# A change to a kernel

A Trainium2 kernel in raw Bass. Each change is traced through the code before it is run; then its result is given, and at the end why.

## The inputs

From the reference program:

~~~python
kernel_name = 'mk_conv_seq_d2_conv_nchw128_r2_e094ff'
~~~

The reference program's inputs, by name, type and shape:

~~~text
x: float32 [32, 64, 56, 56]
L0_conv_w1: float32 [64, 64, 3, 3]
L0_conv_gamma1: float32 [64]
L0_conv_beta1: float32 [64]
L0_conv_w2: float32 [64, 64, 3, 3]
L0_conv_gamma2: float32 [64]
L0_conv_beta2: float32 [64]
L1_conv_a: float32 [64]
L1_conv_b: float32 [64]
L1_conv_alpha_table: float32 [32, 8]
L1_conv_mix: float32 [64, 8]
L1_conv_id_gain: float32 [64]
L1_conv_bias: float32 [64]
~~~

## The kernel

This version passes the check below.

~~~python
from contextlib import ExitStack
import concourse.bass as bass
from concourse import mybir
F32 = mybir.dt.float32
F16 = mybir.dt.float16
BF16 = mybir.dt.bfloat16
ALU = mybir.AluOpType
ACT = mybir.ActivationFunctionType
AX = mybir.AxisListType
N, C, H, W = 32, 64, 56, 56
P = 2 * C
PAIRS = N // 2
PX = H * W
HP, WP = H + 2, W + 2
TAPS = 9
ROWS = 8
TILE = ROWS * W
TILES = H // ROWS
BANK = 512
EPS = 1e-5
SPLIT = 64.0
K = 32
R = 8
CHUNK = PX // 2
CHUNKS = 2 * PAIRS
SUB = CHUNK // 4
MASKS = K // 2
PER_TABLE = MASKS // 4
SIGN_MASKS = (13, 14, 15)
MASKS_VECTOR = MASKS - len(SIGN_MASKS)
MADE = (0, 2, 1, 3)
SHIFT = 192.0
ROUND4 = 1.5 * 2.0 ** 25
GAMMA1, BETA1, GAMMA2, BETA2, SP_A, SP_B, ID_GAIN, BIAS, N_PAR = range(9)
(BN1_S, BN1_B, BN2_S, BN2_B, U_S, U_B, I_B, KAP, NKAP, KAP3, KAP2, NKAP2, C_R4, C_M1, C_1,
 N_CST) = range(16)
def wait_past(eng, sem, count):
    if not isinstance(count, int) or count > 0:
        eng.wait_ge(sem, count)
def made_before(r, q, by_scalar):
    order = [rr + 4 * qq for rr in range(4) for qq in range(PER_TABLE)]
    upto = order[:PER_TABLE * r + q + 1]
    return sum((m in SIGN_MASKS) == by_scalar for m in upto)
def in_front(eng, value):
    number = value if not hasattr(value, "offset") else value.offset * 4
    if not isinstance(number, int):
        eng.to_reg(number)
    return value
def apart(eng, started, *counts):
    if not isinstance(counts[0], int):
        for count in counts:
            in_front(eng, count)
        eng.wait_ge(started, 1)
def convolutions(nc, sem, keep, wts, par_dram, mix_t, alpha_t, x, y1, y2):
    with ExitStack() as ctx:
        def sb(name, shape, dt=F32):
            return ctx.enter_context(nc.sbuf_tensor(name, shape, dt))
        xin = [sb(f"xin{b}", [P, PX]) for b in range(2)]
        split = [[sb(f"split{b}{i}", [P, HP * WP], F16) for i in range(2)] for b in range(2)]
        yout = [sb(f"yout{b}", [P, PX]) for b in range(2)]
        stats = sb("stats", [P, PAIRS * TILES, 6])
        mv = sb("mv", [P, 2])
        mean2 = sb("mean2", [P, 2])
        tmp = sb("tmp", [P, 8])
        raw = [sb(f"w_raw{n}", [P, TAPS * C]) for n in range(2)]
        below = [sb(f"w_below{n}", [P, TAPS * C]) for n in range(2)]
        signs = [sb(f"w_signs{n}", [P, TAPS * C]) for n in range(2)]
        row_scale = sb("row_scale", [P, 2])
        mix_sb = sb("mix_sb", [R, P])
        alpha_sb = sb("alpha_sb", [R, K])
        ident2 = sb("ident2", [P, C])
        ctl = sb("ctl", [P, K + 4])
        step = sb("step", [P, K])
        dsel = sb("dsel", [P, MASKS])
        dhi16 = sb("dhi16", [P, MASKS], F16)
        dhi = sb("dhi", [P, MASKS])
        dlo = sb("dlo", [P, MASKS])
        amax = sb("amax", [P, 2])
        halved = sb("halved", [P, 2])
        acc = ctx.enter_context(nc.psum_tensor("acc", [P, TILES, BANK], F32))
        ps_small = ctx.enter_context(nc.psum_tensor("ps_small", [P, BANK], F32))
        par, cst, avg, thr = keep["par"], keep["cst"], keep["avg"], keep["thr"]
        w_loaded = [sem(f"w_loaded{n}") for n in range(2)]
        small_loaded = sem("small_loaded")
        loaded = [sem(f"x_loaded{b}") for b in range(2)]
        stored = [sem(f"y_stored{b}") for b in range(2)]
        w_chain = sem("w_chain")
        w_ready = sem("first_weights_ready")
        second_weights_ready = sem("second_weights_ready")
        pool_chain = sem("pool_chain")
        averaging_ready = sem("averaging_ready")
        table_ready = sem("table_ready")
        steps_ready = sem("steps_ready")
        chain = sem("table_chain")
        borders_clear = sem("borders_clear")
        normed = sem("normed")
        hi_done = sem("hi_done")
        lo_done = sem("lo_done")
        tile_done = sem("tile_done")
        evacuated = sem("evacuated")
        counted = sem("counted")
        tail = sem("bn_chain")
        stats_ready = sem("stats_ready")
        mean_ready = sem("mean_ready")
        var_ready = sem("var_ready")
        root_ready = sem("root_ready")
        bn_ready = sem("bn_ready")
        block = ctx.enter_context(nc.Block())
        half_rounds = PAIRS // 2
        def inner(t):
            return t[:, :].rearrange("p (h w) -> p h w", h=HP)[:, 1:H + 1, 1:W + 1]
        def rows(t):
            return t[:, :].rearrange("p (h w) -> p h w", h=H)
        def rounds(eng, conv, body):
            first, last = conv * half_rounds, (conv + 1) * half_rounds - 1
            body(first, first)
            with eng.Fori(first + 1, last) as i:
                body(i, None)
            body(last, last)
        def is_last(n):
            return n in (half_rounds - 1, 2 * half_rounds - 1)
        @block.sync
        def _(sp):
            for half in range(2):
                sp.dma_start(raw[0][half * C:(half + 1) * C, :], wts[0]).then_inc(w_loaded[0], 16)
            for b in range(2):
                sp.dma_start(xin[b][:, :], x[b]).then_inc(loaded[b], 16)
            for half in range(2):
                sp.dma_start(raw[1][half * C:(half + 1) * C, :], wts[1]).then_inc(w_loaded[1], 16)
                sp.dma_start(par[half * C:(half + 1) * C, :], par_dram).then_inc(small_loaded, 16)
                sp.dma_start(mix_sb[:, half * C:(half + 1) * C], mix_t).then_inc(small_loaded, 16)
            sp.dma_start(alpha_sb[:, :], alpha_t).then_inc(small_loaded, 16)
            def body(i, n, src, dst, base):
                for b in range(2):
                    g = 2 * i + b
                    if not is_last(n):
                        following = in_front(sp, src[g + 2 - base])
                        sp.wait_ge(lo_done, 2 * g + 2)
                        sp.dma_start(xin[b][:, :], following).then_inc(loaded[b], 16)
                    place = in_front(sp, dst[g - base])
                    sp.wait_ge(evacuated, 2 * g + 2)
                    sp.dma_start(place, yout[b][:, :]).then_inc(stored[b], 16)
                    if n == half_rounds - 1:
                        sp.wait_ge(lo_done, 2 * g + 2)
                        sp.wait_ge(stored[b], 16)
                        sp.dma_start(xin[b][:, :], y1[b]).then_inc(loaded[b], 16)
            rounds(sp, 0, lambda i, n: body(i, n, x, y1, 0))
            for b in range(2):
                sp.wait_ge(stored[b], 16 * half_rounds)
            rounds(sp, 1, lambda i, n: body(i, n, y1, y2, PAIRS))
            for b in range(2):
                px = slice(b * CHUNK, (b + 1) * CHUNK)
                sp.wait_ge(stored[b], 32 * half_rounds)
                if b == 0:
                    sp.wait_ge(stored[1], 32 * half_rounds - 16)
                sp.dma_start(keep["zbuf"][b][:, :], y2[0][:, px]).then_inc(keep["yx_loaded"][b], 16)
                sp.dma_start(keep["lin"][b][:, :], x[0][:, px]).then_inc(keep["yx_loaded"][b], 16)
        @block.gpsimd
        def _(pool):
            done = [0]
            def link(ins):
                done[0] += 1
                ins.then_inc(pool_chain, 1)
                pool.wait_ge(pool_chain, done[0])
            link(pool.memset(avg[:, :], 0.0))
            for base in (0, -C, C):
                link(pool.affine_select(out=avg[:, :], in_=avg[:, :], compare_op=ALU.not_equal, fill=0.5,
                                        base=base, pattern=[[-1, P]], channel_multiplier=1))
            pool.memset(tmp[:, 7:8], 0.0).then_inc(averaging_ready, 1)
            link(pool.memset(ident2[:, :], 0.0))
            for base in (0, -C):
                link(pool.affine_select(out=ident2[:, :], in_=ident2[:, :], compare_op=ALU.not_equal, fill=1.0,
                                        base=base, pattern=[[-1, C]], channel_multiplier=1))
            for c, value in ((C_R4, ROUND4), (C_M1, -1.0), (C_1, 1.0)):
                link(pool.memset(cst[:, c:c + 1], value))
            for m in range(MASKS):
                for half in range(2):
                    value = SHIFT + m + half * MASKS
                    own = slice(half * C, (half + 1) * C)
                    link(pool.memset(thr[own, m:m + 1], 0.5 - value if m in SIGN_MASKS else value))
            pool.wait_ge(w_loaded[1], 32)
            link(pool.tensor_scalar(below[1][:, :], raw[1][:, :], 0.0, None, ALU.is_lt))
            link(pool.tensor_scalar(signs[1][:, :], raw[1][:, :], 0.0, None, ALU.is_gt))
            link(pool.tensor_tensor(signs[1][:, :], signs[1][:, :], below[1][:, :], ALU.subtract))
            pool.wait_ge(w_ready, 1)
            for part in range(2):
                pool.tensor_scalar(keep["w"][1][part][:, :], signs[1][:, :], row_scale[:, part:part + 1],
                                   None, ALU.mult).then_inc(second_weights_ready, 1)
            pool.wait_ge(steps_ready, 1)
            for m in range(MASKS):
                for part, d in enumerate((dhi, dlo)):
                    link(pool.tensor_scalar(keep["diag"][part][:, m, :], ident2[:, :], d[:, m:m + 1], None,
                                            ALU.mult))
        @block.scalar
        def _(act):
            def hi_parts(g, b, i, conv):
                act.wait_ge(loaded[b], 16 * i + 16)
                if conv == 1:
                    act.activation(xin[b][:, :], xin[b][:, :], ACT.Relu, bias=cst[:, BN1_B:BN1_B + 1],
                                   scale=cst[:, BN1_S:BN1_S + 1]).then_inc(normed, 1)
                    act.wait_ge(normed, g + 1 - PAIRS)
                if isinstance(g, int) and g < 2:
                    act.wait_ge(borders_clear, 4)
                else:
                    act.wait_ge(tile_done, TILES * (g - 1))
                for img in range(2):
                    half = slice(img * C, (img + 1) * C)
                    act.activation(inner(split[b][img])[half], rows(xin[b])[half], ACT.Identity,
                                   scale=1.0 / SPLIT).then_inc(hi_done, 1)
            def evacuate(g, b, i):
                wait_past(act, stored[b], 16 * i)
                wait_past(act, counted, TILES * (g - 1))
                for part, (lo, hi) in enumerate(((0, 4), (4, TILES))):
                    act.wait_ge(tile_done, TILES * g + hi)
                    act.activation(yout[b][:, lo * TILE:hi * TILE].rearrange("p (t x) -> p t x", x=TILE),
                                   acc[:, lo:hi, 0:TILE], ACT.Copy).then_inc(evacuated, 1)
            def convolve(conv):
                start = conv * half_rounds
                hi_parts(2 * start, 0, start, conv)
                def body(i, n):
                    hi_parts(2 * i + 1, 1, i, conv)
                    evacuate(2 * i, 0, i)
                    if not is_last(n):
                        hi_parts(2 * i + 2, 0, i + 1, conv)
                    evacuate(2 * i + 1, 1, i)
                rounds(act, conv, body)
                act.wait_ge(var_ready, conv + 1)
                act.activation(tmp[:, 2:3], tmp[:, 1:2], ACT.Sqrt).then_inc(root_ready, 1)
                act.wait_ge(bn_ready, conv + 1)
            convolve(0)
            convolve(1)
        @block.vector
        def _(dve):
            count = {w_chain: 0, chain: 0, tail: 0}
            def link(ins, of):
                count[of] += 1
                ins.then_inc(of, 1)
                dve.wait_ge(of, count[of])
            for part in range(2):
                link(dve.memset(row_scale[part * C:(part + 1) * C, part:part + 1], SPLIT), w_chain)
                link(dve.memset(row_scale[part * C:(part + 1) * C, 1 - part:2 - part], 1.0), w_chain)
            for img in range(2):
                dve.memset(split[0][img][:, :].bitcast(F32), 0.0).then_inc(borders_clear, 1)
            dve.wait_ge(w_loaded[0], 32)
            link(dve.tensor_scalar(below[0][:, :], raw[0][:, :], 0.0, None, ALU.is_lt), w_chain)
            link(dve.scalar_tensor_tensor(out=signs[0][:, :], in0=raw[0][:, :], scalar=0.0, in1=below[0][:, :],
                                          op0=ALU.is_gt, op1=ALU.subtract), w_chain)
            for part in range(2):
                link(dve.tensor_scalar(keep["w"][0][part][:, :], signs[0][:, :], row_scale[:, part:part + 1],
                                       None, ALU.mult), w_chain)
            for img in range(2):
                ins = dve.memset(split[1][img][:, :].bitcast(F32), 0.0).then_inc(borders_clear, 1)
            dve.wait_ge(borders_clear, 4)
            dve.memset(tmp[:, 6:7], 0.0).then_inc(w_ready, 1)
            def lo_parts(g, b):
                for img in range(2):
                    dve.wait_ge(hi_done, 2 * g + img + 1)
                    half = slice(img * C, (img + 1) * C)
                    other = slice((1 - img) * C, (2 - img) * C)
                    dve.scalar_tensor_tensor(out=inner(split[b][img])[other], in0=inner(split[b][img])[half],
                                             scalar=-SPLIT, in1=rows(xin[b])[half], op0=ALU.mult,
                                             op1=ALU.add).then_inc(lo_done, 1)
            def take_stats(g, b, base):
                for t in range(TILES):
                    dve.wait_ge(evacuated, 2 * g + 1 + (t >= 4))
                    dve.bn_stats(stats[:, bass.ds(TILES * (g - base) + t, 1), :],
                                 yout[b][:, t * TILE:(t + 1) * TILE]).then_inc(counted, 1)
            def tables():
                dve.wait_ge(table_ready, 1)
                link(dve.tensor_copy(ctl[:, 2:K + 2], ps_small[:, 0:K]), chain)
                for to, at in ((0, 2), (1, 2), (K + 2, K + 1), (K + 3, K + 1)):
                    link(dve.tensor_copy(ctl[:, to:to + 1], ctl[:, at:at + 1]), chain)
                link(dve.tensor_reduce(amax[:, 0:1], ctl[:, :], AX.X, ALU.max, apply_absolute_value=True), chain)
                link(dve.tensor_scalar(amax[:, 0:1], amax[:, 0:1], 1e-30, None, ALU.max), chain)
                link(dve.reciprocal(amax[:, 1:2], amax[:, 0:1]), chain)
                link(dve.tensor_scalar(ctl[:, :], ctl[:, :], amax[:, 1:2], None, ALU.mult), chain)
                link(dve.tensor_copy(keep["first"][:, :], ctl[:, 0:4]), chain)
                link(dve.tensor_tensor(step[:, :], ctl[:, 4:K + 4], ctl[:, 0:K], ALU.subtract), chain)
                for m in SIGN_MASKS:
                    first = keep["first"][:, m % 4:m % 4 + 1]
                    for k in (m, m + MASKS):
                        link(dve.tensor_scalar(step[:, k:k + 1], step[:, k:k + 1], 0.5, None, ALU.mult), chain)
                        link(dve.tensor_tensor(first, first, step[:, k:k + 1], ALU.add), chain)
                link(dve.tensor_copy(dsel[0:C, :], step[0:C, 0:MASKS]), chain)
                link(dve.tensor_copy(dsel[C:P, :], step[C:P, MASKS:K]), chain)
                link(dve.tensor_copy(dhi16[:, :], dsel[:, :]), chain)
                link(dve.tensor_copy(dhi[:, :], dhi16[:, :]), chain)
                dve.tensor_tensor(dlo[:, :], dsel[:, :], dhi[:, :], ALU.subtract).then_inc(steps_ready, 1)
                half_k = (K - 1) / 2
                def col(c):
                    return cst[:, c:c + 1]
                link(dve.tensor_scalar(col(U_S), par[:, SP_A:SP_A + 1], half_k, None, ALU.mult), chain)
                link(dve.tensor_scalar(col(U_B), par[:, SP_B:SP_B + 1], 1.0, half_k, ALU.add, ALU.mult), chain)
                link(dve.tensor_scalar(col(I_B), col(U_B), SHIFT - 0.5, None, ALU.add), chain)
                for c, f in ((KAP, 1 / 6), (NKAP, -1 / 6), (KAP3, 1 / 2), (KAP2, 1 / 3), (NKAP2, -1 / 3)):
                    link(dve.tensor_scalar(col(c), amax[:, 0:1], f, None, ALU.mult), chain)
            def norm(conv, s, gamma):
                dve.wait_ge(counted, (conv + 1) * PAIRS * TILES)
                dve.bn_aggr(mv[:, :], stats[:, :, :]).then_inc(stats_ready, 1)
                dve.wait_ge(mean_ready, conv + 1)
                link(dve.tensor_copy(mean2[:, :], ps_small[:, 64:66]), tail)
                link(dve.tensor_tensor(tmp[:, 0:1], mv[:, 0:1], mean2[:, 0:1], ALU.subtract), tail)
                link(dve.tensor_tensor(tmp[:, 0:1], tmp[:, 0:1], tmp[:, 0:1], ALU.mult), tail)
                link(dve.tensor_scalar(tmp[:, 0:1], tmp[:, 0:1], EPS, None, ALU.add), tail)
                dve.tensor_tensor(tmp[:, 1:2], tmp[:, 0:1], mean2[:, 1:2], ALU.add).then_inc(var_ready, 1)
                dve.wait_ge(root_ready, conv + 1)
                root, r, t = tmp[:, 2:3], tmp[:, 3:4], tmp[:, 4:5]
                link(dve.reciprocal(r, root), tail)
                link(dve.tensor_tensor(t, r, r, ALU.mult), tail)
                link(dve.tensor_tensor(t, t, tmp[:, 1:2], ALU.mult), tail)
                link(dve.tensor_scalar(t, t, -0.5, 1.5, ALU.mult, ALU.add), tail)
                link(dve.tensor_tensor(r, r, t, ALU.mult), tail)
                scale, bias = cst[:, s:s + 1], cst[:, s + 1:s + 2]
                link(dve.tensor_tensor(scale, r, par[:, gamma:gamma + 1], ALU.mult), tail)
                link(dve.tensor_tensor(t, mean2[:, 0:1], scale, ALU.mult), tail)
                dve.tensor_tensor(bias, par[:, gamma + 1:gamma + 2], t, ALU.subtract).then_inc(bn_ready, 1)
            for conv, (s, gamma) in enumerate(((BN1_S, GAMMA1), (BN2_S, GAMMA2))):
                base = conv * PAIRS
                lo_parts(base, 0)
                def body(i, n):
                    lo_parts(2 * i + 1, 1)
                    take_stats(2 * i, 0, base)
                    if not is_last(n):
                        lo_parts(2 * i + 2, 0)
                    take_stats(2 * i + 1, 1, base)
                    if n == 0:
                        tables()
                rounds(dve, conv, body)
                norm(conv, s, gamma)
        @block.tensor
        def _(pe):
            def conv_pair(g, b, weights):
                for img in range(2):
                    pe.wait_ge(lo_done, 2 * g + img + 1)
                for t in range(TILES):
                    wait_past(pe, evacuated, 2 * (g - 1) + 1 + (t >= 4))
                    for tap in range(TAPS):
                        dy, dx = divmod(tap, 3)
                        for img in range(2):
                            src_rows = split[b][img][:, :].rearrange("p (h w) -> p h w", h=HP)
                            mm = pe.matmul(acc[img * C:(img + 1) * C, t, 0:TILE],
                                           weights[img][:, tap * C:(tap + 1) * C],
                                           src_rows[:, t * ROWS + dy:t * ROWS + dy + ROWS, dx:dx + W],
                                           start=(tap == 0), stop=(tap == TAPS - 1))
                    mm.then_inc(tile_done, 1)
            pe.wait_ge(w_ready, 1)
            for conv in range(2):
                def body(i, n):
                    for b in range(2):
                        conv_pair(2 * i + b, b, keep["w"][conv])
                    if n == 0:
                        pe.wait_ge(small_loaded, 5 * 16)
                        pe.matmul(ps_small[:, 0:K], mix_sb[:, :], alpha_sb[:, :], start=True,
                                  stop=True).then_inc(table_ready, 1)
                rounds(pe, conv, body)
                pe.wait_ge(stats_ready, conv + 1)
                if conv == 0:
                    pe.wait_ge(averaging_ready, 1)
                    pe.wait_ge(second_weights_ready, 2)
                pe.matmul(ps_small[:, 64:66], avg[:, :], mv[:, :], start=True, stop=True).then_inc(mean_ready, 1)
def spline(nc, sem, keep, y2, x, out):
    with ExitStack() as ctx:
        def sb(name, shape, dt=F32):
            return ctx.enter_context(nc.sbuf_tensor(name, shape, dt))
        zbuf = keep["zbuf"]
        lin = keep["lin"]
        cell = [sb(f"cell{b}", [P, CHUNK], BF16) for b in range(2)]
        cell2 = [sb(f"cell2{b}", [P, 2, CHUNK], BF16) for b in range(2)]
        wgt = [[sb(f"wgt{b}{r}", [P, CHUNK]) for r in range(4)] for b in range(2)]
        mask = [[sb(f"mask{s}{q}", [P, 2, CHUNK], BF16) for q in range(PER_TABLE)] for s in range(2)]
        u = sb("u", [P, CHUNK])
        dist = sb("dist", [P, CHUNK])
        gabs = sb("gabs", [P, CHUNK])
        gsq = [sb(f"gsq{b}", [P, CHUNK]) for b in range(2)]
        godd = sb("godd", [P, CHUNK])
        hodd = [sb(f"hodd{b}", [P, CHUNK]) for b in range(2)]
        hsq = sb("hsq", [P, CHUNK])
        tab = [ctx.enter_context(nc.psum_tensor(f"tab{s}", [P, 4, BANK], F32)) for s in range(2)]
        cst, par, thr, first_ctl = keep["cst"], keep["par"], keep["thr"], keep["first"]
        loaded = keep["yx_loaded"]
        copied = [sem(f"cell_copied{b}") for b in range(2)]
        stored = [sem(f"out_stored{b}") for b in range(2)]
        sum_ready = sem("sum_ready")
        scaled = sem("bn2_scaled")
        x_added = [sem(f"x_added{b}") for b in range(2)]
        z_ready = sem("z_ready")
        u_ready = sem("u_ready")
        cell_ready = sem("cell_ready")
        lin_ready = sem("lin_ready")
        clamped = sem("clamped")
        round_ready = sem("round_ready")
        dist_ready = sem("dist_ready")
        sign_ready = sem("sign_ready")
        abs_ready = sem("abs_ready")
        gabs_ready = sem("gabs_ready")
        g_ready = sem("g_ready")
        hsq_ready = sem("hsq_ready")
        h_ready = sem("h_ready")
        odd_ready = sem("odd_ready")
        hodd_ready = sem("hodd_ready")
        even_ready = sem("even_ready")
        f_ready = sem("f_ready")
        hprod_ready = sem("hprod_ready")
        w_ready = sem("w_ready")
        mask_ready = sem("mask_ready")
        sign_mask_ready = sem("sign_mask_ready")
        tab_ready = sem("tab_ready")
        prod_ready = sem("prod_ready")
        added = sem("added")
        scaled_h = sem("scaled_h")
        started = sem("pool_started")
        ones_spare = sb("ones_spare", [P, 1])
        block = ctx.enter_context(nc.Block())
        def cc(c):
            return cst[:, c:c + 1]
        def quarters(t):
            return t[:, :].rearrange("p (q x) -> p q x", q=4)
        def rounds(eng, body, prologue=None):
            def both(j, n):
                for h in range(2):
                    body(j, h, n)
            both(0, 0)
            with eng.Fori(1, PAIRS - 2) as j:
                both(j, None)
            both(PAIRS - 2, PAIRS - 2)
            both(PAIRS - 1, PAIRS - 1)
        def exists(n, h, ahead):
            return n is None or 0 <= 2 * n + h + ahead < CHUNKS
        @block.sync
        def _(sp):
            def part(t, j, b):
                return in_front(sp, t[j][:, b * CHUNK:(b + 1) * CHUNK])
            def load(j, b):
                sp.dma_start(zbuf[b][:, :], part(y2, j, b)).then_inc(loaded[b], 16)
            def spread(c, b):
                made = in_front(sp, MASKS_VECTOR * (c - 1))
                made_signs = in_front(sp, len(SIGN_MASKS) * (c - 1))
                sp.wait_ge(cell_ready, c + 1)
                wait_past(sp, mask_ready, made)
                wait_past(sp, sign_mask_ready, made_signs)
                for img in range(2):
                    for half in range(2):
                        sp.dma_start(cell2[b][half * C:(half + 1) * C, img, :],
                                     cell[b][img * C:(img + 1) * C, :]).then_inc(copied[b], 16)
            spread(0, 0)
            spread(1, 1)
            sp.wait_ge(lin_ready, 1)
            load(1, 0)
            def body(j, h, n):
                c = 2 * j + h
                if exists(n, h, -1):
                    place = part(out, j - 1 + h, 1 - h)
                    sp.wait_ge(added, 64 * c)
                    sp.dma_start(place, lin[1 - h][:, :]).then_inc(stored[1 - h], 16)
                if exists(n, h, 2):
                    spread(c + 2, h)
                if exists(n, h, 3):
                    part(y2, j + 1 + h, 1 - h)
                    sp.wait_ge(lin_ready, c + 2)
                    load(j + 1 + h, 1 - h)
            rounds(sp, body)
            sp.wait_ge(added, 64 * CHUNKS)
            sp.dma_start(out[PAIRS - 1][:, CHUNK:PX], lin[1][:, :]).then_inc(stored[1], 16)
            for b in range(2):
                sp.wait_ge(stored[b], 16 * PAIRS)
        @block.scalar
        def _(act):
            def scale(c, j, b):
                act.wait_ge(loaded[b], 32 + 16 * j)
                act.activation(zbuf[b][:, :], zbuf[b][:, :], ACT.Identity, bias=cc(BN2_B),
                               scale=cc(BN2_S)).then_inc(scaled, 1)
            def begin(c, j, b):
                act.wait_ge(z_ready, c + 1)
                wait_past(act, copied[b], 64 * j)
                act.activation(cell[b][:, :], zbuf[b][:, :], ACT.Identity, bias=cc(I_B),
                               scale=cc(U_S)).then_inc(cell_ready, 1)
                wait_past(act, g_ready, 2 * c)
                act.activation(u[:, :], zbuf[b][:, :], ACT.Identity, bias=cc(U_B),
                               scale=cc(U_S)).then_inc(u_ready, 1)
            def nearest(c):
                act.wait_ge(clamped, c + 1)
                act.activation(dist[:, :], u[:, :], ACT.Identity, bias=cc(C_R4)).then_inc(round_ready, 1)
            def shapes(c, b):
                act.wait_ge(dist_ready, c + 1)
                act.activation(u[:, :], dist[:, :], ACT.Abs).then_inc(abs_ready, 1)
                act.wait_ge(abs_ready, c + 1)
                wait_past(act, w_ready, 4 * c - 2)
                act.activation(gabs[:, :], u[:, :], ACT.Abs, bias=cc(C_M1)).then_inc(gabs_ready, 1)
                act.activation(hodd[b][:, :], dist[:, :], ACT.Sign).then_inc(sign_ready, 1)
                act.wait_ge(gabs_ready, c + 1)
                act.activation(hsq[:, :], gabs[:, :], ACT.Square, bias=cc(C_1), scale=-1.0).then_inc(h_ready, 1)
                act.activation(gsq[b][:, :], u[:, :], ACT.Square, bias=cc(C_M1)).then_inc(g_ready, 1)
                act.activation(godd[:, :], u[:, :], ACT.Identity, bias=cc(NKAP),
                               scale=cc(KAP)).then_inc(g_ready, 1)
            def sign_masks(c, j, b, r):
                for q in range(PER_TABLE):
                    m = r + 4 * q
                    if m in SIGN_MASKS:
                        act.wait_ge(copied[b], 64 * j + 64)
                        wait_past(act, tab_ready, 4 * c + r - 1)
                        act.activation(mask[r % 2][q][:, :, :], cell2[b][:, :, :], ACT.Sign,
                                       bias=thr[:, m:m + 1]).then_inc(sign_mask_ready, 1)
            def linear(c, j, b):
                wait_past(act, stored[b], 16 * j)
                act.activation(lin[b][:, :], zbuf[b][:, :], ACT.Identity, bias=par[:, BIAS:BIAS + 1],
                               scale=par[:, ID_GAIN:ID_GAIN + 1]).then_inc(lin_ready, 1)
            begin(0, 0, 0)
            nearest(0)
            shapes(0, 0)
            begin(1, 0, 1)
            linear(0, 0, 0)
            def body(j, h, n):
                c = 2 * j + h
                sign_masks(c, j, h, 0)
                if exists(n, h, 1):
                    nearest(c + 1)
                sign_masks(c, j, h, 1)
                if exists(n, h, 2):
                    scale(c + 2, j + 1, h)
                if exists(n, h, 1):
                    shapes(c + 1, 1 - h)
                sign_masks(c, j, h, 2)
                sign_masks(c, j, h, 3)
                if exists(n, h, 2):
                    begin(c + 2, j + 1, h)
                if exists(n, h, 1):
                    linear(c + 1, j + h, 1 - h)
            rounds(act, body)
        @block.vector
        def _(dve):
            def first_input(b):
                dve.wait_ge(loaded[b], 32)
                dve.scalar_tensor_tensor(out=zbuf[b][:, :], in0=zbuf[b][:, :], scalar=cc(BN2_S), in1=lin[b][:, :],
                                         op0=ALU.mult, op1=ALU.add).then_inc(sum_ready, 1)
                dve.wait_ge(sum_ready, b + 1)
                dve.tensor_scalar(zbuf[b][:, :], zbuf[b][:, :], cc(BN2_B), 0.0, ALU.add,
                                  ALU.max).then_inc(z_ready, 1)
            def relu(j, b):
                dve.wait_ge(x_added[b], 16 * j)
                dve.tensor_scalar(zbuf[b][:, :], zbuf[b][:, :], 0.0, None, ALU.max).then_inc(z_ready, 1)
            def clamp_u(c):
                dve.wait_ge(u_ready, c + 1)
                dve.tensor_scalar(u[:, :], u[:, :], -1.0, float(K), ALU.max, ALU.min).then_inc(clamped, 1)
            def distance(c):
                dve.wait_ge(round_ready, c + 1)
                dve.scalar_tensor_tensor(out=dist[:, :], in0=dist[:, :], scalar=cc(C_R4), in1=u[:, :],
                                         op0=ALU.subtract, op1=ALU.subtract).then_inc(dist_ready, 1)
            def odd_part(c, b):
                dve.wait_ge(sign_ready, c + 1)
                dve.scalar_tensor_tensor(out=hodd[b][:, :], in0=gabs[:, :], scalar=-1.0, in1=hodd[b][:, :],
                                         op0=ALU.add, op1=ALU.mult).then_inc(hodd_ready, 1)
            def odd_even(c, b):
                dve.wait_ge(g_ready, 2 * c + 2)
                dve.scalar_tensor_tensor(out=godd[:, :], in0=gsq[b][:, :], scalar=-3.0, in1=godd[:, :],
                                         op0=ALU.add, op1=ALU.mult).then_inc(odd_ready, 1)
                dve.wait_ge(odd_ready, c + 1)
                dve.scalar_tensor_tensor(out=gsq[b][:, :], in0=gabs[:, :], scalar=-1.5, in1=gsq[b][:, :],
                                         op0=ALU.add, op1=ALU.mult).then_inc(even_ready, 1)
            def masks(c, j, b, r):
                if r == 0:
                    dve.wait_ge(copied[b], 64 * j + 64)
                wait_past(dve, tab_ready, 4 * c + r - 1)
                for q in range(PER_TABLE):
                    m = r + 4 * q
                    if m in SIGN_MASKS:
                        continue
                    dve.tensor_scalar(mask[r % 2][q][:, :, :], cell2[b][:, :, :], thr[:, m:m + 1], None,
                                      ALU.is_ge).then_inc(mask_ready, 1)
            def product(c, b, r):
                dve.wait_ge(tab_ready, 4 * c + r + 1)
                dve.wait_ge(w_ready, 4 * c + 1 + MADE.index(r))
                dve.scalar_tensor_tensor(out=quarters(wgt[b][r]), in0=tab[r % 2][:, :, 0:SUB],
                                         scalar=first_ctl[:, r:r + 1], in1=quarters(wgt[b][r]),
                                         op0=ALU.add, op1=ALU.mult).then_inc(prod_ready, 1)
            first_input(0)
            clamp_u(0)
            distance(0)
            odd_part(0, 0)
            odd_even(0, 0)
            first_input(1)
            def body(j, h, n):
                c = 2 * j + h
                ahead = exists(n, h, 1)
                masks(c, j, h, 0)
                if ahead:
                    clamp_u(c + 1)
                if exists(n, h, -1):
                    product(c - 1, 1 - h, 3)
                masks(c, j, h, 1)
                if ahead:
                    distance(c + 1)
                product(c, h, 0)
                masks(c, j, h, 2)
                if ahead:
                    odd_part(c + 1, 1 - h)
                if exists(n, h, 2):
                    relu(j + 1, h)
                product(c, h, 1)
                masks(c, j, h, 3)
                if ahead:
                    odd_even(c + 1, 1 - h)
                product(c, h, 2)
            rounds(dve, body)
            product(CHUNKS - 1, 1, 3)
        @block.gpsimd
        def _(pool):
            pool.memset(ones_spare[:, :], 1.0).then_inc(started, 1)
            def add_product(c, b, r):
                apart(pool, started, c + 1, 64 * c + 16 * r, 4 * c + r + 1)
                if r == 0:
                    pool.wait_ge(lin_ready, c + 1)
                wait_past(pool, added, 64 * c + 16 * r)
                pool.wait_ge(prod_ready, 4 * c + r + 1)
                pool.dma_start(lin[b][:, :], wgt[b][r][:, :], accum_op=ALU.add).then_inc(added, 16)
            def add_x(c, j, b):
                pool.wait_ge(scaled, c - 1)
                pool.dma_start(zbuf[b][:, :], x[j][:, b * CHUNK:(b + 1) * CHUNK], accum_op=ALU.add).then_inc(x_added[b], 16)
            def odd_product(c, b):
                apart(pool, started, c + 1)
                pool.wait_ge(h_ready, c + 1)
                pool.tensor_scalar(hsq[:, :], hsq[:, :], cc(NKAP), cc(KAP3), ALU.mult, ALU.add).then_inc(scaled_h, 1)
                pool.wait_ge(scaled_h, c + 1)
                pool.wait_ge(hodd_ready, c + 1)
                pool.tensor_tensor(hodd[b][:, :], hsq[:, :], hodd[b][:, :], ALU.mult).then_inc(hprod_ready, 1)
            def even_part(c, b):
                apart(pool, started, c + 1)
                pool.wait_ge(even_ready, c + 1)
                pool.tensor_scalar(gabs[:, :], gsq[b][:, :], cc(NKAP2), cc(KAP), ALU.mult,
                                   ALU.add).then_inc(f_ready, 1)
                pool.wait_ge(f_ready, 2 * c + 1)
            def even_part_of_odd(c, b):
                pool.tensor_scalar(gsq[b][:, :], gsq[b][:, :], cc(KAP2), cc(KAP2), ALU.mult,
                                   ALU.add).then_inc(f_ready, 1)
                pool.wait_ge(f_ready, 2 * c + 2)
                pool.wait_ge(hprod_ready, c + 1)
            def weight(c, b, r):
                even, odd = (gsq[b], hodd[b]) if r % 2 else (gabs, godd)
                pool.tensor_tensor(wgt[b][r][:, :], even[:, :], odd[:, :],
                                   ALU.add if r >= 2 else ALU.subtract).then_inc(w_ready, 1)
            odd_product(0, 0)
            even_part(0, 0)
            weight(0, 0, 0)
            weight(0, 0, 2)
            def body(j, h, n):
                c = 2 * j + h
                if exists(n, h, -1):
                    add_product(c - 1, 1 - h, 2)
                even_part_of_odd(c, h)
                weight(c, h, 1)
                if exists(n, h, -1):
                    add_product(c - 1, 1 - h, 3)
                weight(c, h, 3)
                if exists(n, h, 2):
                    add_x(c + 2, j + 1, h)
                add_product(c, h, 0)
                if exists(n, h, 1):
                    odd_product(c + 1, 1 - h)
                    even_part(c + 1, 1 - h)
                    weight(c + 1, 1 - h, 0)
                add_product(c, h, 1)
                if exists(n, h, 1):
                    weight(c + 1, 1 - h, 2)
            rounds(pool, body)
            add_product(CHUNKS - 1, 1, 2)
            add_product(CHUNKS - 1, 1, 3)
        @block.tensor
        def _(pe):
            def table(c, r):
                wait_past(pe, prod_ready, 4 * c + r - 1)
                for q in range(PER_TABLE):
                    m = r + 4 * q
                    if m in SIGN_MASKS:
                        pe.wait_ge(sign_mask_ready, len(SIGN_MASKS) * c + made_before(r, q, True))
                    else:
                        pe.wait_ge(mask_ready, MASKS_VECTOR * c + made_before(r, q, False))
                    for sub in range(4):
                        for part in range(2):
                            for img in range(2):
                                mm = pe.matmul(tab[r % 2][img * C:(img + 1) * C, sub, 0:SUB],
                                               keep["diag"][part][:, m, :],
                                               mask[r % 2][q][:, img, sub * SUB:(sub + 1) * SUB],
                                               start=(q == 0 and part == 0),
                                               stop=(q == PER_TABLE - 1 and part == 1))
                mm.then_inc(tab_ready, 1)
            def body(j, h, n):
                for r in range(4):
                    table(2 * j + h, r)
            rounds(pe, body)
def build(nc, x, w1, w2, par_dram, mix_t, alpha_t, out):
    y1 = nc.dram_tensor("y1_scratch", (PAIRS, P, PX), F32).ap()
    y2 = nc.dram_tensor("y2_scratch", (PAIRS, P, PX), F32).ap()
    x_pairs = x.rearrange("(j a) c h w -> j (a c) (h w)", a=2)
    out_pairs = out.rearrange("(j a) c h w -> j (a c) (h w)", a=2)
    with ExitStack() as ctx:
        def sb(name, shape, dt=F32):
            return ctx.enter_context(nc.sbuf_tensor(name, shape, dt))
        def sem(name):
            return ctx.enter_context(nc.semaphore(name))
        keep = {
            "par": sb("par_sb", [P, N_PAR]),
            "cst": sb("cst", [P, N_CST]),
            "avg": sb("avg", [P, P]),
            "thr": sb("thr", [P, MASKS]),
            "first": sb("first", [P, 4]),
            "w": [[sb(f"w{n}_{i}", [P, TAPS * C], F16) for i in range(2)] for n in range(2)],
            "zbuf": [sb(f"zbuf{b}", [P, CHUNK]) for b in range(2)],
            "lin": [sb(f"lin{b}", [P, CHUNK]) for b in range(2)],
            "yx_loaded": [sem(f"yx_loaded{b}") for b in range(2)],
            "diag": [sb(f"diag{i}", [P, MASKS, C], F16) for i in range(2)],
        }
        convolutions(nc, sem, keep, (w1, w2), par_dram, mix_t, alpha_t, x_pairs, y1, y2)
        spline(nc, sem, keep, y2, x_pairs, out_pairs)
def kernel(x, L0_conv_w1, L0_conv_gamma1, L0_conv_beta1, L0_conv_w2, L0_conv_gamma2, L0_conv_beta2,
           L1_conv_a, L1_conv_b, L1_conv_alpha_table, L1_conv_mix, L1_conv_id_gain, L1_conv_bias):
    import numpy as np
    import concourse.bacc as bacc
    from concourse.bass_utils import run_bass_kernel_spmd
    arrays = {
        "x": np.ascontiguousarray(x),
        "w1": np.ascontiguousarray(np.asarray(L0_conv_w1).transpose(1, 2, 3, 0).reshape(C, TAPS * C)),
        "w2": np.ascontiguousarray(np.asarray(L0_conv_w2).transpose(1, 2, 3, 0).reshape(C, TAPS * C)),
        "par": np.stack([np.asarray(v) for v in (L0_conv_gamma1, L0_conv_beta1, L0_conv_gamma2, L0_conv_beta2,
                                                 L1_conv_a, L1_conv_b, L1_conv_id_gain, L1_conv_bias)], axis=1),
        "mix_t": np.ascontiguousarray(np.asarray(L1_conv_mix).T),
        "alpha_t": np.ascontiguousarray(np.asarray(L1_conv_alpha_table).T),
    }
    nc = bacc.Bacc("TRN2", target_bir_lowering=False, num_devices=1)
    args = [nc.dram_tensor("in_" + name, a.shape, F32, kind="ExternalInput").ap() for name, a in arrays.items()]
    out = nc.dram_tensor("out", (N, C, H, W), F32, kind="ExternalOutput").ap()
    build(nc, *args, out)
    result = run_bass_kernel_spmd(nc, [{"in_" + name: a for name, a in arrays.items()}], core_ids=[0])
    return result.results[0]["out"]
~~~

## The check

Each version is built for the chip and then run in the instruction-level simulator with its race detector on. The run must end, and the outputs must be finite and agree with the reference within bounds. A version can fail by a data race, a semaphore race, a deadlock, NaN or inf, wrong values, a read of memory that it has not written, or a refusal by the build. The simulator fills memory that was never written with NaN and refuses most reads of bytes that still belong to an earlier tile.

## Change 1, to the kernel above

~~~diff
--- before.py
+++ after.py
@@ -443,21 +443,18 @@
                         sp.dma_start(cell2[b][half * C:(half + 1) * C, img, :],
                                      cell[b][img * C:(img + 1) * C, :]).then_inc(copied[b], 16)
             spread(0, 0)
-            spread(1, 1)
-            sp.wait_ge(lin_ready, 1)
-            load(1, 0)
             def body(j, h, n):
                 c = 2 * j + h
+                if exists(n, h, 2):
+                    part(y2, j + 1, h)
+                    sp.wait_ge(lin_ready, c + 1)
+                    load(j + 1, h)
+                if exists(n, h, 1):
+                    spread(c + 1, 1 - h)
                 if exists(n, h, -1):
                     place = part(out, j - 1 + h, 1 - h)
                     sp.wait_ge(added, 64 * c)
                     sp.dma_start(place, lin[1 - h][:, :]).then_inc(stored[1 - h], 16)
-                if exists(n, h, 2):
-                    spread(c + 2, h)
-                if exists(n, h, 3):
-                    part(y2, j + 1 + h, 1 - h)
-                    sp.wait_ge(lin_ready, c + 2)
-                    load(j + 1 + h, 1 - h)
             rounds(sp, body)
             sp.wait_ge(added, 64 * CHUNKS)
             sp.dma_start(out[PAIRS - 1][:, CHUNK:PX], lin[1][:, :]).then_inc(stored[1], 16)
@@ -469,29 +466,36 @@
                 act.wait_ge(loaded[b], 32 + 16 * j)
                 act.activation(zbuf[b][:, :], zbuf[b][:, :], ACT.Identity, bias=cc(BN2_B),
                                scale=cc(BN2_S)).then_inc(scaled, 1)
-            def begin(c, j, b):
+            def cells(c, j, b):
                 act.wait_ge(z_ready, c + 1)
                 wait_past(act, copied[b], 64 * j)
                 act.activation(cell[b][:, :], zbuf[b][:, :], ACT.Identity, bias=cc(I_B),
                                scale=cc(U_S)).then_inc(cell_ready, 1)
+            def position(c, b):
+                act.wait_ge(z_ready, c + 1)
                 wait_past(act, g_ready, 2 * c)
+                wait_past(act, gabs_ready, c)
                 act.activation(u[:, :], zbuf[b][:, :], ACT.Identity, bias=cc(U_B),
                                scale=cc(U_S)).then_inc(u_ready, 1)
             def nearest(c):
                 act.wait_ge(clamped, c + 1)
+                wait_past(act, sign_ready, c)
                 act.activation(dist[:, :], u[:, :], ACT.Identity, bias=cc(C_R4)).then_inc(round_ready, 1)
-            def shapes(c, b):
+            def magnitude(c):
                 act.wait_ge(dist_ready, c + 1)
                 act.activation(u[:, :], dist[:, :], ACT.Abs).then_inc(abs_ready, 1)
+            def factors(c, b):
                 act.wait_ge(abs_ready, c + 1)
                 wait_past(act, w_ready, 4 * c - 2)
+                act.activation(gsq[b][:, :], u[:, :], ACT.Square, bias=cc(C_M1)).then_inc(g_ready, 1)
                 act.activation(gabs[:, :], u[:, :], ACT.Abs, bias=cc(C_M1)).then_inc(gabs_ready, 1)
-                act.activation(hodd[b][:, :], dist[:, :], ACT.Sign).then_inc(sign_ready, 1)
-                act.wait_ge(gabs_ready, c + 1)
-                act.activation(hsq[:, :], gabs[:, :], ACT.Square, bias=cc(C_1), scale=-1.0).then_inc(h_ready, 1)
-                act.activation(gsq[b][:, :], u[:, :], ACT.Square, bias=cc(C_M1)).then_inc(g_ready, 1)
                 act.activation(godd[:, :], u[:, :], ACT.Identity, bias=cc(NKAP),
                                scale=cc(KAP)).then_inc(g_ready, 1)
+                act.activation(hodd[b][:, :], dist[:, :], ACT.Sign).then_inc(sign_ready, 1)
+            def quarter_on(c):
+                act.wait_ge(gabs_ready, c + 1)
+                wait_past(act, hprod_ready, c)
+                act.activation(hsq[:, :], gabs[:, :], ACT.Square, bias=cc(C_1), scale=-1.0).then_inc(h_ready, 1)
             def sign_masks(c, j, b, r):
                 for q in range(PER_TABLE):
                     m = r + 4 * q
@@ -504,27 +508,34 @@
                 wait_past(act, stored[b], 16 * j)
                 act.activation(lin[b][:, :], zbuf[b][:, :], ACT.Identity, bias=par[:, BIAS:BIAS + 1],
                                scale=par[:, ID_GAIN:ID_GAIN + 1]).then_inc(lin_ready, 1)
-            begin(0, 0, 0)
+            cells(0, 0, 0)
+            position(0, 0)
             nearest(0)
-            shapes(0, 0)
-            begin(1, 0, 1)
-            linear(0, 0, 0)
+            magnitude(0)
+            factors(0, 0)
+            quarter_on(0)
+            position(1, 1)
+            nearest(1)
             def body(j, h, n):
                 c = 2 * j + h
-                sign_masks(c, j, h, 0)
-                if exists(n, h, 1):
-                    nearest(c + 1)
-                sign_masks(c, j, h, 1)
+                linear(c, j, h)
+                if exists(n, h, 1):
+                    cells(c + 1, j + h, 1 - h)
+                    magnitude(c + 1)
                 if exists(n, h, 2):
                     scale(c + 2, j + 1, h)
-                if exists(n, h, 1):
-                    shapes(c + 1, 1 - h)
+                sign_masks(c, j, h, 0)
+                sign_masks(c, j, h, 1)
+                if exists(n, h, 1):
+                    factors(c + 1, 1 - h)
                 sign_masks(c, j, h, 2)
+                if exists(n, h, 1):
+                    quarter_on(c + 1)
+                if exists(n, h, 2):
+                    position(c + 2, h)
                 sign_masks(c, j, h, 3)
                 if exists(n, h, 2):
-                    begin(c + 2, j + 1, h)
-                if exists(n, h, 1):
-                    linear(c + 1, j + h, 1 - h)
+                    nearest(c + 2)
             rounds(act, body)
         @block.vector
         def _(dve):
@@ -546,13 +557,14 @@
                 dve.scalar_tensor_tensor(out=dist[:, :], in0=dist[:, :], scalar=cc(C_R4), in1=u[:, :],
                                          op0=ALU.subtract, op1=ALU.subtract).then_inc(dist_ready, 1)
             def odd_part(c, b):
+                dve.wait_ge(g_ready, 2 * c + 2)
+                dve.scalar_tensor_tensor(out=godd[:, :], in0=gsq[b][:, :], scalar=-3.0, in1=godd[:, :],
+                                         op0=ALU.add, op1=ALU.mult).then_inc(odd_ready, 1)
+            def quarter_on(c, b):
                 dve.wait_ge(sign_ready, c + 1)
                 dve.scalar_tensor_tensor(out=hodd[b][:, :], in0=gabs[:, :], scalar=-1.0, in1=hodd[b][:, :],
                                          op0=ALU.add, op1=ALU.mult).then_inc(hodd_ready, 1)
-            def odd_even(c, b):
-                dve.wait_ge(g_ready, 2 * c + 2)
-                dve.scalar_tensor_tensor(out=godd[:, :], in0=gsq[b][:, :], scalar=-3.0, in1=godd[:, :],
-                                         op0=ALU.add, op1=ALU.mult).then_inc(odd_ready, 1)
+            def even_shape(c, b):
                 dve.wait_ge(odd_ready, c + 1)
                 dve.scalar_tensor_tensor(out=gsq[b][:, :], in0=gabs[:, :], scalar=-1.5, in1=gsq[b][:, :],
                                          op0=ALU.add, op1=ALU.mult).then_inc(even_ready, 1)
@@ -575,30 +587,32 @@
             first_input(0)
             clamp_u(0)
             distance(0)
+            first_input(1)
             odd_part(0, 0)
-            odd_even(0, 0)
-            first_input(1)
+            quarter_on(0, 0)
+            even_shape(0, 0)
+            clamp_u(1)
             def body(j, h, n):
                 c = 2 * j + h
-                ahead = exists(n, h, 1)
+                if exists(n, h, 1):
+                    distance(c + 1)
                 masks(c, j, h, 0)
-                if ahead:
-                    clamp_u(c + 1)
                 if exists(n, h, -1):
                     product(c - 1, 1 - h, 3)
                 masks(c, j, h, 1)
-                if ahead:
-                    distance(c + 1)
                 product(c, h, 0)
                 masks(c, j, h, 2)
-                if ahead:
+                if exists(n, h, 1):
                     odd_part(c + 1, 1 - h)
+                    quarter_on(c + 1, 1 - h)
                 if exists(n, h, 2):
                     relu(j + 1, h)
+                if exists(n, h, 1):
+                    even_shape(c + 1, 1 - h)
                 product(c, h, 1)
+                if exists(n, h, 2):
+                    clamp_u(c + 2)
                 masks(c, j, h, 3)
-                if ahead:
-                    odd_even(c + 1, 1 - h)
                 product(c, h, 2)
             rounds(dve, body)
             product(CHUNKS - 1, 1, 3)
@@ -615,10 +629,11 @@
             def add_x(c, j, b):
                 pool.wait_ge(scaled, c - 1)
                 pool.dma_start(zbuf[b][:, :], x[j][:, b * CHUNK:(b + 1) * CHUNK], accum_op=ALU.add).then_inc(x_added[b], 16)
-            def odd_product(c, b):
+            def odd_scale(c):
                 apart(pool, started, c + 1)
                 pool.wait_ge(h_ready, c + 1)
                 pool.tensor_scalar(hsq[:, :], hsq[:, :], cc(NKAP), cc(KAP3), ALU.mult, ALU.add).then_inc(scaled_h, 1)
+            def odd_product(c, b):
                 pool.wait_ge(scaled_h, c + 1)
                 pool.wait_ge(hodd_ready, c + 1)
                 pool.tensor_tensor(hodd[b][:, :], hsq[:, :], hodd[b][:, :], ALU.mult).then_inc(hprod_ready, 1)
@@ -627,39 +642,41 @@
                 pool.wait_ge(even_ready, c + 1)
                 pool.tensor_scalar(gabs[:, :], gsq[b][:, :], cc(NKAP2), cc(KAP), ALU.mult,
                                    ALU.add).then_inc(f_ready, 1)
-                pool.wait_ge(f_ready, 2 * c + 1)
             def even_part_of_odd(c, b):
                 pool.tensor_scalar(gsq[b][:, :], gsq[b][:, :], cc(KAP2), cc(KAP2), ALU.mult,
                                    ALU.add).then_inc(f_ready, 1)
-                pool.wait_ge(f_ready, 2 * c + 2)
-                pool.wait_ge(hprod_ready, c + 1)
             def weight(c, b, r):
                 even, odd = (gsq[b], hodd[b]) if r % 2 else (gabs, godd)
+                if r == 0:
+                    pool.wait_ge(f_ready, 2 * c + 1)
+                if r == 1:
+                    pool.wait_ge(f_ready, 2 * c + 2)
+                    pool.wait_ge(hprod_ready, c + 1)
                 pool.tensor_tensor(wgt[b][r][:, :], even[:, :], odd[:, :],
                                    ALU.add if r >= 2 else ALU.subtract).then_inc(w_ready, 1)
-            odd_product(0, 0)
             even_part(0, 0)
             weight(0, 0, 0)
-            weight(0, 0, 2)
+            odd_scale(0)
             def body(j, h, n):
                 c = 2 * j + h
                 if exists(n, h, -1):
                     add_product(c - 1, 1 - h, 2)
                 even_part_of_odd(c, h)
-                weight(c, h, 1)
+                weight(c, h, 2)
+                if exists(n, h, 2):
+                    add_x(c + 2, j + 1, h)
                 if exists(n, h, -1):
                     add_product(c - 1, 1 - h, 3)
+                odd_product(c, h)
+                weight(c, h, 1)
+                add_product(c, h, 0)
                 weight(c, h, 3)
-                if exists(n, h, 2):
-                    add_x(c + 2, j + 1, h)
-                add_product(c, h, 0)
-                if exists(n, h, 1):
-                    odd_product(c + 1, 1 - h)
+                if exists(n, h, 1):
                     even_part(c + 1, 1 - h)
+                add_product(c, h, 1)
+                if exists(n, h, 1):
                     weight(c + 1, 1 - h, 0)
-                add_product(c, h, 1)
-                if exists(n, h, 1):
-                    weight(c + 1, 1 - h, 2)
+                    odd_scale(c + 1)
             rounds(pool, body)
             add_product(CHUNKS - 1, 1, 2)
             add_product(CHUNKS - 1, 1, 3)
~~~

### Trace

1. Diff, in order.
 - SP: `spread(1, 1)` and `load(1, 0)` leave the prologue. The body becomes load(c+2), spread(c+1), store(c-1), using `lin_ready`, `cell_ready`, `added`, `stored`.
 - ScalarE helpers: `begin` splits into `cells` and `position`; `shapes` splits into `magnitude`, `factors`, `quarter_on`. New waits are on `gabs_ready`, `sign_ready`, `hprod_ready`. `gsq` is written before `gabs`, and `hsq` is made last.
 - ScalarE body: `linear(c)` comes first; the other stages are respread.
 - VectorE: `odd_part` now makes godd, `quarter_on` makes hodd, `even_shape` makes gsq. `distance` and `clamp_u` move.
 - GpSimd: `odd_product` splits into `odd_scale` and `odd_product`; the f_ready and hprod waits move into `weight`. `even_part` now precedes both halves of the old `odd_product`.

2. SP loads, c=0. `load(1,0)` waits `lin_ready` 1, which `linear(0)` raises at the head of ScalarE's first body. The earlier readers of zbuf[0], `cells(0)` and `position(0)`, sit ahead of it on ScalarE's strict FIFO. The load brings `loaded[0]` to 32+16=48; `scale(2,1,0)` waits 32+16·1=48. At c=29, the last trip with `exists(n,h,2)`, load(15,1) waits 30 and linear(29) makes the 30th. The counts agree.

3. Spread and stores. `spread(c+1)` waits `cell_ready` c+2, 13·c masks and 3·c sign masks, so every mask through chunk c-1, the previous user of cell2[1-h], is finished. `cells(c+1)` waits `copied[1-h]` at 64·(j+h), the earlier spreads from that cell buffer. `linear(c)` waits `stored[b]` 16·j, the stores through chunk c-2. SP issues that store at the end of body c-1, after `added` 64·(c-1).

4. Can these form a cycle? Take c=2.
 - ScalarE's linear(2) needs the store of chunk 0, which needs `added` 64, so GpSimd body 1 must issue add_product(0,3).
 - Ahead of that is add_x(3), which waits scaled 2. scale(3) lies in ScalarE body 1, behind load(3), and load(3) needs lin_ready 2, from linear(1) in the same ScalarE body.
 - product(0,3) runs in VectorE body 1 after masks(1,0), which needs spread(1) from SP body 0, which needs cells(1) in ScalarE body 0.
 All of these lie earlier. relu(2) waits `x_added`, from add_x(2), which follows only weight(0,2) on GpSimd. position(2) then waits for relu(2). clamp_u(2) follows product(0,1), whose sign mask 13 is made before position(2). No cycle appears. At c=31 the `exists` guards remove the lookahead on both producer and consumer.

5. Weight numbering. `MADE = (0, 2, 1, 3)`. GpSimd's order per chunk is weight 0 (ahead), then 2, 1, 3. Thus product(c,0) at 4c+1, product(c,1) at 4c+3, product(c,2) at 4c+2 and product(c,3) at 4c+4 match. `weight(c,h,2)` overwrites wgt[h][2], last read by chunk c-2's accumulating DMA; add_product(c-1,0) earlier waited `added` 64(c-1), covering it.

6. Reuse across chunks. `factors(c)` waits `w_ready` 4c-2, chunk c-1's weights 0 and 2: the last readers of gabs and godd. The same value exceeds 4(c-2)+4, so gsq[b] and hodd[b] are released too. hsq is released by `hprod_ready` c. `nearest(c)` waits `sign_ready` c before replacing dist. `magnitude` waits `dist_ready`, after VectorE has read u.

7. gsq within a chunk. `odd_part` waits g_ready 2c+2, covering both gsq and godd from ScalarE. `even_shape` waits odd_ready before writing gsq in place. GpSimd's `even_part_of_odd` rewrites gsq after `weight(c,0)` waited f_ready 2c+1, so `even_part` has finished reading. weight 1 waits 2c+2. These close.

8. gabs within a chunk. The accesses for chunk 0, up to GpSimd's overwrite, are:
 - ScalarE writes: `act.activation(gabs[:, :], u[:, :], ACT.Abs`, raising gabs_ready.
 - VectorE reads in `quarter_on` and `even_shape`.
 - ScalarE reads: `act.activation(hsq[:, :], gabs[:, :], ACT.Square, ...).then_inc(h_ready, 1)`.
 - GpSimd overwrites: `pool.tensor_scalar(gabs[:, :], gsq[b][:, :], ...)`.
 Which wait places ScalarE's read before GpSimd's overwrite? Formerly `odd_product` stood ahead of `even_part` and began with `pool.wait_ge(h_ready, c + 1)`. Now GpSimd's prologue is `even_part(0, 0)`, `weight(0, 0, 0)`, `odd_scale(0)`; the h_ready wait comes afterwards.

9. Could `even_ready` imply the read? `even_part(0)` waits even_ready 1. VectorE raises it after odd_part (g_ready 2) and quarter_on (sign_ready 1). On ScalarE the order is gsq, gabs, godd, hodd Sign, and only then the hsq read. The latest ScalarE event implied is Sign, the instruction immediately before the hsq read. Issue order of later instructions gives nothing: hsq may start after Sign has posted. `apart` at c=0 returns with no wait, since the count is an int; inside the loop it waits only `started` 1. The Trainium skill's overview states that the engines run in parallel and synchronise only through semaphores, so no implicit order remains.

10. Does a later trip order it by another route? Body c: ScalarE runs factors(c+1), sign_masks(c,2), quarter_on(c+1). GpSimd reaches even_part(c+1) after add_product(c,0) and weight(c,3), then waits even_ready c+2. add_product(c,0) depends on table (c,0); odd_product(c) depends on chunk c's hodd. `relu`, ahead of even_shape, depends on x_added and scaled. None implies h_ready c+2. VectorE's even_shape(c+1) needs only Sign of c+1. ScalarE, meanwhile, first waits copied and tab_ready for sign_masks(c,2), so the read has extra delay. With values c=1: h_ready 2 is checked by odd_scale(1), two GpSimd operations after gabs has been replaced. The gap recurs in every chunk.

11. Would timing hide it? In the prologue, VectorE must run up to three operations over 1568 columns after g_ready, and ScalarE's hsq read probably finishes meanwhile. The value may then be right, yet nothing enforces it: the read and the overwrite cover the same [128,1568] fp32 bytes. A detector that judges ordering reports this pair regardless of the actual start times.

12. Remaining operands: all moved ScalarE, VectorE and GpSimd compute operations use SBUF tensors as before, without new types or sizes. Semaphore increments remain one engine per semaphore, with unchanged per-chunk counts. No semaphore race is visible.

13. Ranking: the unordered gabs read in ScalarE `quarter_on(0)` against the GpSimd write in `even_part(0)` comes first, and repeats for each chunk. Deadlock and count errors were not found; wrong values would need an unlucky schedule. The forecast is a data race on gabs.

Verdict before the run: it fails with a data race (chance of passing: 7 in 100).

### Result

The version failed with a data race.

~~~text
RaceCondition: Single-core race (core 0)
WRITE(gabs) without proper synchronization with prior op READ(gabs) which is Activation instruction #155, but this WRITE is only synchronized with Activation instructions through #154.
Prior Instruction I-3097 : ACT Activation wait:S[gabs_ready]>=1 out=[dt.float32@hsq_set:[[1568, 128], [1, 1568]]] in=[dt.float32@gabs_set:[[1568, 128], [1, 1568]], dt.float32@cst_set+14:[[15, 128], [1, 1]], -1, 0] func=ActivationFunctionType.Square  update:S[h_ready]++1
Current Instruction I-3799 :  PL TensorScalarPtr wait:S[even_ready]>=1 out=[dt.float32@gabs_set:[[1568, 128], [1, 1568]]] in=[dt.float32@gsq0_set:[[1568, 128], [1, 1568]], dt.float32@cst_set+11:[[15, 128], [1, 1]], dt.float32@cst_set+7:[[15, 128], [1, 1]]] op0=AluOpType.mult reverse0=False op1=AluOpType.add reverse1=False apply_transpose=False is_tensor_scalar_addr=False is_scalar_tensor_tensor=False is_tensor_tensor_scan=False negate_second_output=False  update:S[f_ready]++1
~~~

## Trying a fix

Steps 8 to 10 found this fault. Activation #155 is the Square that reads gabs for h_ready; the GpSimd write waits only even_ready, hence Activation through #154, the Sign. `even_part` must wait for h_ready c+1 before replacing gabs, in prologue and loop alike.

~~~diff
--- before.py
+++ after.py
@@ -640,4 +640,5 @@
             def even_part(c, b):
                 apart(pool, started, c + 1)
+                pool.wait_ge(h_ready, c + 1)
                 pool.wait_ge(even_ready, c + 1)
                 pool.tensor_scalar(gabs[:, :], gsq[b][:, :], cc(NKAP2), cc(KAP), ALU.mult,
~~~

The wait puts every Square read of gabs before its overwrite. The new risk is a cycle: ScalarE's quarter_on(c+1) waits hprod_ready c+1 and tab_ready 4c+1, but odd_product(c) stands ahead of even_part(c+1) on GpSimd, and table(c,0) needs nothing after it. The next h_ready increment follows hprod_ready, so the counts hold. A second fault hidden by the first remains the main risk. Chance of passing: 86 in 100.

The patched version passed the check.

The pass confirms that the added wait removes the reported race and brings no deadlock or other failure in the simulator; the patched version was not run on a chip. It cures the fault. One wait named in the fix stands elsewhere: `quarter_on(c+1)` itself waits `gabs_ready` c+2 and `hprod_ready` c+1, and the wait for `tab_ready` 4c+1 is in `sign_masks(c, j, h, 2)`, ahead of it on ScalarE. The argument against a cycle is unaffected. The patch gives up the overlap of ScalarE's square with GpSimd's `even_part` write. Placing `odd_scale` ahead of `even_part`, prologue and loop alike, would be another place to mend, not run.

## Why change 1 failed

In the passing kernel `odd_product` stood before `even_part` and waited for `h_ready`; that wait protected the same overwrite.

The rule comes from the Trainium skill's overview: engines run in parallel, are ordered only by semaphores, and unsynchronised access to the same memory is a real hazard. A chip could therefore replace `gabs` before the square has read it; not run.

The trace in hindsight. Step 9 decided it: `even_ready` reaches back to the Sign only. Step 8 had already found the wait that moved, and step 10 holds for the later trips.

One side remark is false. Step 4 says add_x(2) "follows only weight(0,2) on GpSimd"; ahead of it also stand `even_part_of_odd(0, 0)` and the prologue's `even_part(0, 0)`, `weight(0, 0, 0)` and `odd_scale(0)`. All of them can finish from chunk 0's shapes, so the conclusion of no cycle is unaffected.

The pass of the patched version, which only adds a wait, settles the deadlock doubt of step 4 in the simulator. Step 11's remark that the prologue's read probably finishes in time is a guess about timing.

To carry over. When operations on two engines are reordered, take each overwrite of a shared buffer and list its earlier readers on every engine. Then check that a semaphore wait before the overwrite reaches, directly or through a chain of waits, the completion of each reader on another engine, not merely of the instruction issued just before it.
